# A change to a kernel

A Trainium2 kernel in Tile. Each change is traced through the code before it is run; then its result is given, and at the end why.

## The inputs

From the reference program:

~~~python
kernel_name = 'mk_adaln_d1_jaxref_r8_a389e4'
~~~

The reference program's inputs, by name, type and shape:

~~~text
L0_attn_x: float32 [16, 512, 128]
L0_attn_wq: float32 [128, 128]
L0_attn_bq: float32 [128]
L0_attn_wk: float32 [128, 128]
L0_attn_bk: float32 [128]
L0_attn_wv: float32 [128, 128]
L0_attn_bv: float32 [128]
L0_attn_wo: float32 [128, 128]
L0_attn_bo: float32 [128]
L0_ffn_gate_w: float32 [8, 128]
L0_ffn_w1: float32 [8, 128, 128]
L0_ffn_w2: float32 [8, 128, 128]
L0_ffn_w3: float32 [8, 128, 128]
L0_ffn_w1s: float32 [1, 128, 128]
L0_ffn_w2s: float32 [1, 128, 128]
L0_ffn_w3s: float32 [1, 128, 128]
L0_c: float32 [16, 128]
L0_wmod: float32 [128, 768]
~~~

## The kernel

This version passes the check below.

~~~python
import math
from contextlib import ExitStack
import numpy as np
import concourse.bass as bass
import concourse.tile as tile
from concourse import mybir
from concourse._compat import with_exitstack
F32 = mybir.dt.float32
BF16 = mybir.dt.bfloat16
I32 = mybir.dt.int32
AF = mybir.ActivationFunctionType
ALU = mybir.AluOpType
AX = mybir.AxisListType
PSUM = bass.MemoryType.PSUM
DRAM = bass.MemoryType.DRAM
P = 128
B, S, D = 16, 512, 128
H, DH, WINDOW = 16, 8, 32
E = 8
NT = S // P
QB = 64
NB = S // QB
QM = 32
KM = QM + 2 * WINDOW
U = 128
NU = S // U
G, J = 4, 4
SP = S + 2 * WINDOW
EPS = 1e-5
SCALE = DH ** -0.5
NEG = -1e30
GROUPS = (4, 4, 4, 3, 1)
MAX_T = 4 * max(GROUPS)
QUAD = 4
ROUND = 12582912.0
def quads_of(nb):
    return -(-(2 * nb * NT + E - 1) // QUAD)
MAX_R = QUAD * quads_of(max(GROUPS))
@with_exitstack
def adaln_block(ctx: ExitStack, tc: tile.TileContext, x, wq, bq, wk, bk, wv, bv, wo, bo,
                gate_w, w1, w2, w3, w1s, w2s, w3s, c, wmod, k_wide, k_onehot, out):
    nc = tc.nc
    const = ctx.enter_context(tc.tile_pool(name="const", bufs=1))
    dram = ctx.enter_context(tc.tile_pool(name="dram", bufs=1, space=DRAM))
    x_p = ctx.enter_context(tc.tile_pool(name="x", bufs=6))
    def mm(o, lhsT, rhs, start=True, stop=True):
        nc.tensor.matmul(o, lhsT, rhs, start=start, stop=stop)
    wide = const.tile([P, k_wide.shape[1]], F32, name="wide")
    nc.sync.dma_start(out=wide, in_=k_wide)
    ident = wide[:, 0:128]
    rank = wide[:, 128:136]
    head_of_row = wide[:, 136:140]
    head_of_col = wide[:, 140:652].rearrange("p (j c) -> p j c", j=4)
    upto = wide[:, 652:716].rearrange("p (e k) -> p e k", e=E)
    count = wide[:, 716:844]
    full = wide[:, 844:860]
    own_row = wide[:, 860:861]
    packed = const.tile([P, k_onehot.shape[1]], BF16, name="packed")
    nc.scalar.dma_start(out=packed, in_=k_onehot)
    ident_bf = packed[:, 0:128]
    query_of = packed[:, 128:256]
    band_m = packed[:, 256 : 256 + 3 * 4 * KM].rearrange("p (v i k) -> p v i k", v=3, i=4)
    n0 = 256 + 12 * KM
    band_w = packed[:, n0 : n0 + 2 * P].rearrange("p (h k) -> p h k", h=2)
    n0 += 2 * P
    add_w = packed[:, n0 : n0 + 3 * P].rearrange("p (v k) -> p v k", v=3)
    n0 += 3 * P
    pieces_0 = packed[:, n0 : n0 + 512]
    n0 += 512
    before = packed[:, n0 : n0 + P]
    n0 += P
    ones = packed[:, n0 : n0 + P]
    small = const.tile([28, D], F32, name="small")
    nc.scalar.dma_start(out=small[0:16, :], in_=c)
    nc.scalar.dma_start(out=small[16:24, :], in_=gate_w)
    for n, v in enumerate((bq, bk, bo, bv)):
        nc.scalar.dma_start(out=small[24 + n : 25 + n, :], in_=v.unsqueeze(0))
    once = ctx.enter_context(ExitStack())
    setup = once.enter_context(tc.tile_pool(name="setup", bufs=1))
    wmod_sb = setup.tile([P, 6 * D], F32, name="wmod_sb")
    nc.scalar.dma_start(out=wmod_sb, in_=wmod)
    w_in = []
    for n, w in enumerate((wq, wk, wv, wo)):
        t = setup.tile([P, D], F32, name=f"w_in{n}")
        nc.scalar.dma_start(out=t, in_=w)
        w_in.append(t)
    xs = {}
    def load_x(b):
        if b < B:
            xs[b] = x_p.tile([P, NT, D], F32, tag="x", name=f"x{b}")
            nc.sync.dma_start(out=xs[b], in_=x[b].rearrange("(t p) d -> p t d", p=P))
    for b in range(3):
        load_x(b)
    ws_sb = const.tile([P, 3, D], F32, name="ws_sb")
    for n, w in enumerate((w1s, w3s, w2s)):
        nc.sync.dma_start(out=ws_sb[:, n, :], in_=w[0])
    w1s_sb, w3s_sb, w2s_sb = (ws_sb[:, n, :] for n in range(3))
    experts = dram.tile([E, P, 3 * D], F32, name="experts")
    for n, w in enumerate((w1, w3, w2)):
        nc.sync.dma_start(out=experts[:, :, n * D : (n + 1) * D], in_=w)
    neg_half = const.tile([P, NT], F32, name="neg_half")
    nc.gpsimd.memset(neg_half, -0.5)
    NPC = 5
    pieces_of = []
    for n in range(NPC):
        t = const.tile([P, 4, G, 32], BF16, name=f"pieces{n}")
        nc.gpsimd.tensor_copy(t.rearrange("p i g r -> p (i g r)"), pieces_0)
        pieces_of.append(t)
    NVO = 3
    v_own_of = []
    for n in range(NVO):
        t = const.tile([P, 4, 4 * (P + DH)], F32, name=f"v_own{n}")
        nc.gpsimd.memset(t, 0.0)
        v_own_of.append(t)
    nc.scalar.activation(small[0:16, :], small[0:16, :], AF.Silu)
    wT = []
    smallT = const.tile([P, 28], F32, name="smallT")
    modT = const.tile([P, 6, B], F32, name="modT")
    with tc.tile_pool(name="setup_ps", bufs=2, space=PSUM) as pp:
        ps = pp.tile([P, 512], F32, tag="s", name="ps_small")
        nc.tensor.transpose(ps[:, 0:28], small, ident[0:28, 0:28])
        nc.vector.tensor_copy(smallT, ps[:, 0:28])
        pm = pp.tile([P, 512], F32, tag="s", name="ps_mod")
        for m in range(6):
            mm(pm[:, m * B : (m + 1) * B], wmod_sb[:, m * D : (m + 1) * D], smallT[:, 0:B])
        nc.vector.tensor_copy(modT.rearrange("p m b -> p (m b)"), pm[:, 0 : 6 * B])
        for n in range(4):
            ps = pp.tile([P, 512], F32, tag="s", name=f"ps_w{n}")
            nc.tensor.transpose(ps[:, 0:D], w_in[n], ident)
            t = const.tile([P, D], F32, name=f"wT{n}")
            nc.vector.tensor_copy(t, ps[:, 0:D])
            wT.append(t)
        ps = pp.tile([P, 512], F32, tag="s", name="ps_bo")
        mm(ps[:, 0:1], wT[3], smallT[:, 27:28])
        nc.vector.tensor_tensor(smallT[:, 26:27], ps[:, 0:1], smallT[:, 26:27], ALU.add)
        ps = pp.tile([P, 512], F32, tag="s", name="ps_rows")
        mm(ps[0:B, 0 : 3 * D], smallT[:, 0:B], wmod_sb[:, 3 * D : 6 * D])
        rows = setup.tile([B, 3, D], F32, name="rows")
        nc.vector.tensor_copy(rows.rearrange("p m d -> p (m d)"), ps[0:B, 0 : 3 * D])
    wqT, wkT, wvT, woT = wT
    gate_wT = smallT[:, 16:24]
    bq_c, bk_c, bo_c = (smallT[:, 24 + n : 25 + n] for n in range(3))
    for m in (1, 4):
        nc.vector.tensor_scalar_add(modT[:, m, :], modT[:, m, :], 1.0)
    def gate(t, shape, name):
        mag = setup.tile(shape, F32, name=f"mag_{name}")
        nc.vector.scalar_tensor_tensor(mag, t, -1.0, t, ALU.mult, ALU.max)
        nc.vector.tensor_scalar_max(mag, mag, 0.25)
        sign = setup.tile(shape, F32, name=f"sign_{name}")
        nc.vector.tensor_scalar(sign, t, 0.0, 2.0, ALU.is_ge, ALU.mult)
        nc.vector.scalar_tensor_tensor(t, sign, -1.0, mag, ALU.add, ALU.mult)
    gate(modT[:, 2, :], [P, B], "cols")
    nc.vector.tensor_scalar_add(rows[:, 1, :], rows[:, 1, :], 1.0)
    gate(rows[:, 2, :], [B, D], "rows")
    mod_rows = dram.tile([B, 3, D], F32, name="mod_rows")
    nc.sync.dma_start(out=mod_rows[:, :, :], in_=rows)
    def mod(m, b):
        return modT[:, m, b : b + 1]
    once.close()
    def rows_of(b, m0, m1, t):
        nc.sync.dma_start(
            out=t, in_=mod_rows[b : b + 1, m0:m1, :].rearrange("b m d -> b (m d)").to_broadcast([P, (m1 - m0) * D])
        )
    first_of = [sum(GROUPS[:g]) for g in range(len(GROUPS))]
    group_of = [g for g, nb in enumerate(GROUPS) for _ in range(nb)]
    scores = [const.tile([P, nb * NT, E], F32, name=f"scores{g}") for g, nb in enumerate(GROUPS)]
    table = [dram.tile([2 * nb * S, D], F32, name=f"table{g}") for g, nb in enumerate(GROUPS)]
    result = [dram.tile([quads_of(nb) * QUAD * P, D], F32, name=f"result{g}") for g, nb in enumerate(GROUPS)]
    with ExitStack() as c1:
        act = c1.enter_context(tc.tile_pool(name="act", bufs=2))
        wk_p = c1.enter_context(tc.tile_pool(name="wk", bufs=3))
        tiny = c1.enter_context(tc.tile_pool(name="tiny", bufs=4))
        ps_s = c1.enter_context(tc.tile_pool(name="ps_s", bufs=3, space=PSUM))
        ps_m = c1.enter_context(tc.tile_pool(name="ps_m", bufs=2, space=PSUM))
        def misc(name):
            return ps_m.tile([P, 512], F32, tag="m", name=name)
        def moments(b, name):
            stats = tiny.tile([P, NT, 6], F32, tag="stats", name=f"stats_{name}")
            mv = tiny.tile([P, NT, 2], F32, tag="mv", name=f"mv_{name}")
            for t in range(NT):
                nc.vector.bn_stats(stats[:, t, :], xs[b][:, t, :])
            for t in range(NT):
                nc.vector.bn_aggr(mv[:, t, :], stats[:, t, :])
            veps = tiny.tile([P, NT], F32, tag="veps", name=f"veps_{name}")
            rstd = tiny.tile([P, NT], F32, tag="rstd", name=f"rstd_{name}")
            nc.gpsimd.tensor_scalar_add(veps, mv[:, :, 1], EPS)
            nc.gpsimd.tensor_tensor(rstd, veps, neg_half, ALU.pow)
            return mv, rstd
        def transposed_to(ps, src):
            for t in range(NT):
                nc.tensor.transpose(ps[:, t * P : (t + 1) * P], src[:, t, :], ident)
        class Batch:
            pass
        def project(b):
            m = made[b] = Batch()
            mv, rstd = moments(b, f"a{b}")
            yield
            xn = wk_p.tile([P, NT, D], F32, tag="xn", name=f"xn_{b}", bufs=1)
            for t in range(NT):
                nc.vector.tensor_scalar(
                    xn[:, t, :], xs[b][:, t, :], mv[:, t, 0:1], rstd[:, t : t + 1],
                    ALU.subtract, ALU.mult,
                )
            yield
            m.hT = hT = act.tile([P, SP], F32, tag="hT", name=f"hT_{b}")
            m.kT = kT = act.tile([P, SP], F32, tag="kT", name=f"kT_{b}")
            for t in (hT, kT):
                nc.gpsimd.memset(t[:, 0:WINDOW], 0.0)
                nc.gpsimd.memset(t[:, SP - WINDOW : SP], 0.0)
            ps = misc(f"xnT_{b}")
            transposed_to(ps, xn)
            nc.scalar.activation(hT[:, WINDOW : WINDOW + S], ps, AF.Identity, bias=mod(0, b), scale=mod(1, b))
            yield
            ps = misc(f"q_{b}")
            mm(ps, wqT, hT[:, WINDOW : WINDOW + S])
            qT = wk_p.tile([P, S], F32, tag="qT", name=f"qT_{b}", bufs=1)
            nc.scalar.activation(qT, ps, AF.Identity, bias=bq_c)
            m.q_own = act.tile([P, S // QM, J, QM], F32, tag="q_own", name=f"q_own_{b}")
            for j in range(J):
                nc.vector.tensor_scalar_mul(
                    m.q_own[:, :, j, :], qT.rearrange("p (i q) -> p i q", q=QM), head_of_row[:, j : j + 1]
                )
            yield
            ps = misc(f"k_{b}")
            mm(ps, wkT, hT[:, WINDOW : WINDOW + S])
            nc.scalar.activation(kT[:, WINDOW : WINDOW + S], ps, AF.Identity, bias=bk_c)
        def project_v(b):
            m = made[b]
            hT = m.hT
            m.v_own = []
            for half in range(2):
                ps = misc(f"v_{b}_{half}")
                for n in range(4):
                    i = half * 4 + n
                    mm(ps[:, n * D : (n + 1) * D], hT[:, i * QB : i * QB + P], wvT)
                t = v_own_of[(2 * b + half) % NVO]
                nc.vector.tensor_copy(
                    t.rearrange("p n (j c) -> p n j c", j=J)[:, :, :, 0:P]
                    .rearrange("p n j (g c) -> p n j g c", g=G)[:, :, :, :, 0:DH],
                    ps.rearrange("p (n g j c) -> p n j g c", n=4, g=G, j=J),
                )
                m.v_own += [t[:, n, 0 : 4 * P].rearrange("p (j c) -> p j c", j=J) for n in range(4)]
                yield
        def edge(u):
            return 0 if u == 0 else 2 if u == NU - 1 else 1
        n_steps = [0]
        def score_banks(name):
            t = [ps_s.tile([P, 2, 512], F32, tag="s", name=f"{name}_{n}") for n in range(2)]
            return t, [t[g // 2][:, g % 2, :] for g in range(G)]
        def row_max(b, u, kT, q_own):
            neg = tiny.tile([P, 4, G], F32, tag="neg", name=f"neg_{b}_{u}")
            tiles, bank = score_banks(f"s_{b}_{u}")
            for g in range(G):
                r = slice(32 * g, 32 * g + 32)
                mm(bank[g][:, 0 : 4 * KM], query_of[r], band_m[r, edge(u)].rearrange("p i k -> p (i k)"),
                   stop=False)
            for i in range(4):
                n = 4 * u + i
                for g in range(G):
                    r = slice(32 * g, 32 * g + 32)
                    mm(bank[g][:, i * KM : (i + 1) * KM], q_own[r, n].rearrange("p j q -> p (j q)"),
                       kT[r, n * QM : n * QM + KM], start=False, stop=i == 3)
            for n in range(2):
                nc.vector.tensor_reduce(
                    neg[:, :, 2 * n : 2 * n + 2].rearrange("p i g -> p g i"),
                    tiles[n][:, :, 0 : 4 * KM].rearrange("p g (i k) -> p g i k", i=4),
                    AX.X, ALU.max, negate=True,
                )
            pieces = pieces_of[(b * NU + u) % NPC]
            for n in range(3):
                nc.gpsimd.tensor_copy(pieces[:, :, :, n], neg)
                if n < 2:
                    nc.gpsimd.tensor_tensor(neg, neg, pieces[:, :, :, n], ALU.subtract)
            return pieces
        def shifts(b, u, pieces):
            ps = misc(f"neg_{b}_{u}")
            for i in range(4):
                mm(ps[:, i * P : (i + 1) * P], pieces[:, i].rearrange("p g r -> p (g r)"), ident_bf)
            sh = wk_p.tile([P, 512], BF16, tag="sh", name=f"sh_{b}_{u}")
            nc.scalar.copy(sh, ps)
            return sh
        def weights(b, u, kT, q_own, sh):
            tiles, bank = score_banks(f"t_{b}_{u}")
            rows = [slice(32 * g, 32 * g + 32) for g in range(G)]
            for h in range(2):
                for g in range(G):
                    mm(bank[g].rearrange("p (a h c) -> p a h c", a=2, h=2)[:, :, h, :],
                       band_w[rows[g], h, :], query_of[rows[g]].unsqueeze(1).to_broadcast([32, 2, P]),
                       start=h == 0, stop=False)
            for a in range(2):
                for g in range(G):
                    k0 = (2 * u + a) * QB
                    mm(bank[g][:, a * 256 : (a + 1) * 256], kT[rows[g], k0 : k0 + P],
                       q_own[rows[g], 4 * u + 2 * a : 4 * u + 2 * a + 2].rearrange("p h j q -> p (h j q)"),
                       start=False, stop=False)
            for g in range(G):
                mm(bank[g], add_w[rows[g], edge(u), :], sh[rows[g]], start=False)
            w = wk_p.tile([P, G, 512], F32, tag="w", name=f"w_{b}_{u}", bufs=2)
            for n in range(2):
                nc.scalar.activation(w[:, 2 * n : 2 * n + 2, :], tiles[n], AF.Exp, scale=SCALE)
            return w
        def average(b, u, w, v_own, oT):
            ps = misc(f"o_{b}_{u}")
            w = w.rearrange("p g (a h j q) -> p g a h j q", a=2, h=2, j=J)
            for n in range(2):
                for a in range(2):
                    for j in range(J):
                        for g in range(G):
                            r = slice(32 * g, 32 * g + 32)
                            c0 = (n * 2 + a) * QB
                            mm(ps[r, c0 : c0 + QB],
                               head_of_col[:, j, 0:32] if n else v_own[2 * u + a][:, j, r],
                               w[:, g, a, :, j, :], start=j == 0, stop=j == J - 1)
                if n == 0:
                    yield
            rec = tiny.tile([P, U], F32, tag="rec", name=f"rec_{b}_{u}")
            nc.vector.reciprocal(rec, ps[:, U : 2 * U])
            nc.vector.tensor_tensor(oT[:, u * U : (u + 1) * U], ps[:, 0:U], rec, ALU.mult)
        def finish(b, oT):
            ps = misc(f"y_{b}")
            mm(ps, woT, oT)
            y = wk_p.tile([P, S], F32, tag="y", name=f"y_{b}", bufs=2)
            nc.vector.tensor_scalar(y, ps, bo_c, mod(2, b), ALU.add, ALU.mult)
            yield
            ps = misc(f"yT_{b}")
            for t in range(NT):
                nc.tensor.transpose(ps[:, t * P : (t + 1) * P], y[:, t * P : (t + 1) * P], ident)
            flat = xs[b].rearrange("p t d -> p (t d)")
            nc.vector.tensor_tensor(flat, ps, flat, ALU.add)
            mv, rstd = moments(b, f"f{b}")
            mb = wk_p.tile([P, 3, D], F32, tag="mb", name=f"mb_{b}", bufs=2)
            rows_of(b, 0, 3, mb.rearrange("p m d -> p (m d)"))
            yield
            h2 = wk_p.tile([P, NT, D], F32, tag="h2", name=f"h2_{b}", bufs=5)
            h2_of[b] = h2
            for t in range(NT):
                nc.vector.scalar_tensor_tensor(
                    h2[:, t, :], xs[b][:, t, :], mv[:, t, 0:1], mb[:, 1, :], ALU.subtract, ALU.mult
                )
            for t in range(NT):
                nc.vector.scalar_tensor_tensor(
                    h2[:, t, :], h2[:, t, :], rstd[:, t : t + 1], mb[:, 0, :], ALU.mult, ALU.add
                )
            yield
            ps = misc(f"h2T_{b}")
            transposed_to(ps, h2)
            h2T = wk_p.tile([P, S], F32, tag="h2T", name=f"h2T_{b}", bufs=2)
            nc.scalar.copy(h2T, ps)
            yield
            ps = misc(f"lg_{b}")
            for t in range(NT):
                mm(ps[:, t * E : (t + 1) * E], h2T[:, t * P : (t + 1) * P], gate_wT)
            n = b - first_of[group_of[b]]
            nc.scalar.copy(
                scores[group_of[b]][:, n * NT : (n + 1) * NT, :].rearrange("p t e -> p (t e)"),
                ps[:, 0 : NT * E],
            )
            yield
            h = gated(f"sh_{b}", lambda o, w: mm(o, w, h2T), w1s_sb, w3s_sb)
            yield
            ps = misc(f"ys_{b}")
            for t in range(NT):
                mm(ps[:, t * D : (t + 1) * D], h[:, t * P : (t + 1) * P], w2s_sb)
            y = wk_p.tile([P, S], F32, tag="y", name=f"ysg_{b}", bufs=2)
            nc.vector.tensor_tensor(
                y.rearrange("p (t d) -> p t d", d=D), ps.rearrange("p (t d) -> p t d", d=D),
                mb[:, 2, :].unsqueeze(1).to_broadcast([P, NT, D]), ALU.mult,
            )
            nc.vector.tensor_tensor(flat, flat, y, ALU.add)
            nc.sync.dma_start(out=out[b].rearrange("(t p) d -> p t d", p=P), in_=xs[b])
            yield
        h2_of = {}
        def gated(name, both, w_silu, w_mul):
            t = ps_s.tile([P, 2, 512], F32, tag="s", name=f"uv_{name}")
            both(t[:, 0, :], w_silu)
            both(t[:, 1, :], w_mul)
            a = wk_p.tile([P, 512], F32, tag="g", name=f"g_{name}", bufs=2)
            nc.scalar.activation(a, t[:, 0, :], AF.Tanh, scale=0.5)
            nc.vector.scalar_tensor_tensor(a, a, 1.0, t[:, 0, :], ALU.add, ALU.mult)
            h = wk_p.tile([P, 512], F32, tag="h", name=f"h_{name}", bufs=2)
            nc.vector.scalar_tensor_tensor(h, a, 0.5, t[:, 1, :], ALU.mult, ALU.mult)
            return h
        def route(g):
            nb, b0 = GROUPS[g], first_of[g]
            n, nr, n_e = nb * NT, quads_of(nb) * QUAD, 4 * nb
            sc = scores[g]
            def new(tag, shape, dtype=F32, bufs=1):
                most = math.prod({"n": MAX_T, "r": MAX_R}.get(k, k) for k in shape)
                shape = [{"n": n, "r": nr}.get(k, k) for k in shape]
                t = tiny.tile([P, most], dtype, tag=tag, name=f"{tag}_{g}", bufs=bufs)[:, 0 : math.prod(shape)]
                if len(shape) == 1:
                    return t
                names = "abc"[: len(shape)]
                return t.rearrange(
                    f"p ({' '.join(names)}) -> p {' '.join(names)}", **{x: k for x, k in zip(names[1:], shape[1:])}
                )
            def bc(t):
                return t.unsqueeze(2).to_broadcast([P, n, E])
            r = sorts[g] = Batch()
            r.top = new("r_top", [2, "n"])
            def best(p, k):
                m = r.top[:, k, :]
                nc.vector.tensor_reduce(m, p, AX.X, ALU.max)
                eq = new("r_eq", ["n", E])
                nc.vector.tensor_tensor(eq, p, bc(m), ALU.is_equal)
                nc.vector.tensor_tensor(eq, eq, rank.unsqueeze(1).to_broadcast([P, n, E]), ALU.mult)
                first = new("r_first", ["n"])
                nc.vector.tensor_reduce(first, eq, AX.X, ALU.max)
                one = new(f"r_one{k}", ["n", E])
                nc.vector.tensor_tensor(one, eq, bc(first), ALU.is_equal)
                return one
            m = new("r_m", ["n"])
            nc.vector.tensor_reduce(m, sc, AX.X, ALU.max)
            nc.vector.tensor_tensor(sc, sc, bc(m), ALU.subtract)
            nc.scalar.activation(sc, sc, AF.Exp)
            yield
            tot = new("r_tot", ["n"])
            nc.vector.tensor_reduce(tot, sc, AX.X, ALU.add)
            nc.vector.reciprocal(tot, tot)
            nc.vector.tensor_tensor(sc, sc, bc(tot), ALU.mult)
            one = [best(sc, 0)]
            yield
            rest = new("r_rest", ["n", E])
            nc.vector.scalar_tensor_tensor(rest, one[0], -2.0, sc, ALU.mult, ALU.add)
            one.append(best(rest, 1))
            mk = new("r_mk", ["n", E], BF16)
            nc.vector.tensor_tensor(mk, one[0], one[1], ALU.add)
            cnt = new("r_cnt", [E])
            nc.vector.tensor_reduce(cnt, mk.rearrange("p n e -> p e n"), AX.X, ALU.add)
            cnt_b = new("r_cntb", [E], BF16)
            nc.vector.tensor_copy(cnt_b, cnt)
            for bb in range(nb):
                for k in range(2):
                    rows = wk_p.tile([P, NT, D], F32, tag="rows", name=f"rows_{b0 + bb}_{k}", bufs=2)
                    nc.gpsimd.tensor_tensor(
                        rows, h2_of[b0 + bb],
                        r.top[:, k, bb * NT : (bb + 1) * NT].unsqueeze(2).to_broadcast([P, NT, D]), ALU.mult,
                    )
                    nc.sync.dma_start(
                        out=table[g].rearrange("(k n p) d -> p k n d", k=2, p=P)[:, k, bb * NT : (bb + 1) * NT, :],
                        in_=rows,
                    )
            yield
            ps = misc(f"rk_{g}")
            mm(ps[:, 0 : n * E], before, mk.rearrange("p n e -> p (n e)"), stop=n == 1)
            for k in range(1, n):
                mm(ps[:, k * E : n * E], ones, mk[:, 0 : n - k].rearrange("p n e -> p (n e)"), start=False, stop=k == n - 1)
            mm(ps[:, 256 : 256 + E], ones, cnt_b)
            cmp_ = new("r_cmp", [E, 16])[:, :, 0:n_e]
            nc.vector.tensor_tensor(
                cmp_, ps[:, 256 : 256 + E].unsqueeze(2).to_broadcast([P, E, n_e]),
                full[:, 0:n_e].unsqueeze(1).to_broadcast([P, E, n_e]), ALU.is_gt,
            )
            tiles = new("r_tiles", [E])
            nc.vector.tensor_reduce(tiles, cmp_, AX.X, ALU.add)
            sq = new("r_sq", [E, E])
            nc.vector.tensor_tensor(sq, upto, tiles.unsqueeze(1).to_broadcast([P, E, E]), ALU.mult)
            ends = new("r_ends", [E])
            nc.vector.tensor_reduce(ends, sq, AX.X, ALU.add)
            start = new("r_start", [E])
            nc.vector.tensor_tensor(start, ends, tiles, ALU.subtract)
            slot = new("r_slot", ["n", E])
            nc.vector.scalar_tensor_tensor(
                slot, start.unsqueeze(1).to_broadcast([P, n, E]), float(P),
                ps[:, 0 : n * E].rearrange("p (n e) -> p n e", e=E), ALU.mult, ALU.add,
            )
            yield
            pos = new("r_pos", [2, "n"])
            for k in range(2):
                nc.vector.tensor_tensor(one[k], one[k], slot, ALU.mult)
                nc.vector.tensor_reduce(pos[:, k, :], one[k], AX.X, ALU.add)
            r.pos = new("r_posi", [2, "n"], I32, bufs=3)
            nc.vector.tensor_copy(r.pos, pos)
            tile_ = new("r_tile", [2, "n"])
            nc.vector.tensor_scalar(tile_, pos, 1.0 / P, 0.5 / P - 0.5, ALU.mult, ALU.add)
            nc.vector.tensor_scalar_add(tile_, tile_, ROUND)
            nc.vector.tensor_scalar_add(tile_, tile_, -ROUND)
            row = new("r_row", [2, "n"])
            nc.vector.scalar_tensor_tensor(row, tile_, -float(P), pos, ALU.mult, ALU.add)
            past = new("r_past", ["r", E - 1])
            nc.vector.tensor_tensor(
                past, ends[:, 0 : E - 1].unsqueeze(1).to_broadcast([P, nr, E - 1]),
                count[:, 0:nr].unsqueeze(2).to_broadcast([P, nr, E - 1]), ALU.is_le,
            )
            expert = new("r_expert", ["r"])
            nc.vector.tensor_reduce(expert, past, AX.X, ALU.add)
            r.expert = new("r_experti", ["r"], I32, bufs=3)
            nc.vector.tensor_copy(r.expert, expert)
            yield
            tile_ = tile_.rearrange("p k n -> p (k n)")
            row = row.rearrange("p k n -> p (k n)")
            source = new("r_source", [2, "r"])
            C = 8
            for k0 in range(0, 2 * n, C):
                at = tile_[:, k0 : k0 + C].unsqueeze(2).to_broadcast([P, C, nr])
                number = new("r_number", [C, 2, "r"], BF16, bufs=2)
                nc.vector.tensor_tensor(
                    number[:, :, 0, :], at, count[:, 0:nr].unsqueeze(1).to_broadcast([P, C, nr]), ALU.is_equal
                )
                nc.vector.tensor_scalar_mul(number[:, :, 1, :], number[:, :, 0, :], own_row)
                nc.vector.tensor_tensor(
                    number[:, :, 0, :], number[:, :, 0, :],
                    count[:, k0 : k0 + C].unsqueeze(2).to_broadcast([P, C, nr]), ALU.mult,
                )
                at_row = new("r_at_row", [C, P], BF16, bufs=2)
                nc.vector.tensor_tensor(
                    at_row, row[:, k0 : k0 + C].unsqueeze(2).to_broadcast([P, C, P]),
                    count.unsqueeze(1).to_broadcast([P, C, P]), ALU.is_equal,
                )
                yield
                ps = misc(f"inv_{g}_{k0}")
                for k in range(C):
                    mm(ps[:, 0 : 2 * nr], at_row[:, k, :], number[:, k].rearrange("p t r -> p (t r)"),
                       start=k == 0, stop=k == C - 1)
                flat = source.rearrange("p t r -> p (t r)")
                if k0 == 0:
                    nc.vector.tensor_copy(flat, ps[:, 0 : 2 * nr])
                else:
                    nc.vector.tensor_tensor(flat, ps[:, 0 : 2 * nr], flat, ALU.add)
            r.source = new("r_sourcei", ["r"], I32, bufs=3)
            nc.vector.scalar_tensor_tensor(r.source, source[:, 0], float(P), source[:, 1], ALU.mult, ALU.add)
        sorts = {}
        def fetch_rows(g, q):
            r = sorts[g]
            x = wk_p.tile([P, QUAD, D], F32, tag="xg", name=f"xg_{g}_{q}", bufs=3)
            for k in range(QUAD):
                s = q * QUAD + k
                nc.gpsimd.indirect_dma_start(
                    out=x[:, k, :], out_offset=None, in_=table[g][:, :],
                    in_offset=bass.IndirectOffsetOnAxis(ap=r.source[:, s : s + 1], axis=0),
                )
            return x
        def fetch_weights(g, q):
            w = wk_p.tile([P, QUAD, 3 * D], F32, tag="wg", name=f"wg_{g}_{q}", bufs=3)
            for k in range(QUAD):
                s = q * QUAD + k
                e = nc.sync.value_load(sorts[g].expert[0:1, s : s + 1], min_val=0, max_val=E - 1)
                nc.sync.dma_start(out=w[:, k, :], in_=experts[bass.ds(e, 1)].rearrange("e p c -> p (e c)"))
            return w
        def turned(g, q, x):
            ps = misc(f"xT_{g}_{q}")
            transposed_to(ps, x)
            xT = wk_p.tile([P, 512], F32, tag="xT", name=f"xT_{g}_{q}", bufs=2)
            nc.scalar.copy(xT, ps)
            return xT
        def hidden(g, q, xT, w):
            def both(o, n):
                for k in range(QUAD):
                    mm(o[:, k * P : (k + 1) * P], w[:, k, n * D : (n + 1) * D], xT[:, k * P : (k + 1) * P])
            return gated(f"{g}_{q}", both, 0, 1)
        def outcome(g, q, h, w):
            ps = misc(f"ye_{g}_{q}")
            for k in range(QUAD):
                mm(ps[:, k * D : (k + 1) * D], h[:, k * P : (k + 1) * P], w[:, k, 2 * D : 3 * D])
            y = wk_p.tile([P, QUAD, D], F32, tag="ye", name=f"ye_{g}_{q}", bufs=2)
            nc.vector.tensor_copy(y.rearrange("p k d -> p (k d)"), ps)
            nc.sync.dma_start(
                out=result[g].rearrange("(t p) d -> p t d", p=P)[:, q * QUAD : (q + 1) * QUAD, :], in_=y
            )
        def combine(g):
            r = sorts[g]
            late = None
            def add():
                if late is not None:
                    b, ys, gb, xb = late
                    nc.vector.tensor_tensor(ys[0], ys[0], ys[1], ALU.add)
                    nc.vector.tensor_tensor(ys[0], ys[0], gb.unsqueeze(1).to_broadcast([P, NT, D]), ALU.mult)
                    nc.vector.tensor_tensor(ys[0], ys[0], xb, ALU.add)
                    nc.sync.dma_start(out=out[b].rearrange("(t p) d -> p t d", p=P), in_=ys[0])
            for b in range(first_of[g], first_of[g] + GROUPS[g]):
                ys = []
                for k in range(2):
                    y = wk_p.tile([P, NT, D], F32, tag="yg", name=f"yg_{b}_{k}", bufs=4)
                    for t in range(NT):
                        s = (b - first_of[g]) * NT + t
                        nc.gpsimd.indirect_dma_start(
                            out=y[:, t, :], out_offset=None, in_=result[g][:, :],
                            in_offset=bass.IndirectOffsetOnAxis(ap=r.pos[:, k, s : s + 1], axis=0),
                        )
                    ys.append(y)
                    if k == 0:
                        yield
                add()
                gb = wk_p.tile([P, D], F32, tag="gb", name=f"gb_{b}", bufs=2)
                rows_of(b, 2, 3, gb)
                xb = wk_p.tile([P, NT, D], F32, tag="xb", name=f"xb_{b}", bufs=2)
                nc.sync.dma_start(out=xb, in_=out[b].rearrange("(t p) d -> p t d", p=P))
                late = b, ys, gb, xb
                yield
            yield
            add()
        FETCH = 2
        stream = [(g, q) for g, nb in enumerate(GROUPS) for q in range(quads_of(nb))]
        fetched, in_a, in_b, combines = [], [], [], []
        n_fetched, n_done, n_sorted = [0], [0], [0]
        def fetch_some():
            while n_fetched[0] < len(stream) and len(fetched) < FETCH:
                g, q = stream[n_fetched[0]]
                if g >= n_sorted[0]:
                    return
                fetched.append((g, q, fetch_rows(g, q)))
                n_fetched[0] += 1
        def beat_c():
            if in_b:
                g, q, h, w = in_b.pop(0)
                outcome(g, q, h, w)
                n_done[0] += 1
                if q == quads_of(GROUPS[g]) - 1:
                    combines.append(combine(g))
        def beat_b():
            if in_a:
                g, q, xT, w = in_a.pop(0)
                in_b.append((g, q, hidden(g, q, xT, w), w))
        def beat_a():
            if fetched:
                g, q, x = fetched.pop(0)
                in_a.append((g, q, turned(g, q, x), fetch_weights(g, q)))
            fetch_some()
        def combining():
            while combines:
                if next(combines[0], 0) is None:
                    return
                combines.pop(0)
        def routing():
            for g in routes:
                if next(routes[g], 0) is None:
                    return
                if n_sorted[0] == g:
                    n_sorted[0] += 1
                    fetch_some()
                    return
        AHEAD = 3
        steps = [(b, u) for b in range(B) for u in range(NU)]
        made, maxima = {}, {}
        projects, values, finishes, routes = {}, {}, {}, {}
        def projecting(b):
            if b < B:
                if b not in projects:
                    projects[b] = project(b)
                    values[b] = project_v(b)
                next(projects[b], None)
        def projecting_v(b):
            if b < B:
                next(values[b], None)
        def finishing(b):
            if 0 <= b < B and b in finishes:
                next(finishes[b], None)
        def finished(b):
            if 0 <= b < B and group_of[b] not in routes and b == first_of[group_of[b]] + GROUPS[group_of[b]] - 1:
                routes[group_of[b]] = route(group_of[b])
        places = {
            (0, 0): [lambda b: load_x(b + 3), lambda b: finishing(b - 2), lambda b: finished(b - 2),
                     lambda b: projecting(b + 2), lambda b: routing()],
            (0, 1): [lambda b: finishing(b - 2)],
            (0, 2): [lambda b: routing(), lambda b: combining()],
            (1, 0): [lambda b: beat_c(), lambda b: finishing(b - 1), lambda b: projecting_v(b + 1),
                     lambda b: projecting(b + 2), lambda b: routing()],
            (1, 1): [lambda b: beat_b()],
            (1, 2): [lambda b: routing(), lambda b: combining()],
            (1, 3): [lambda b: projecting(b + 2), lambda b: beat_a()],
            (2, 0): [lambda b: beat_c(), lambda b: finishing(b - 1), lambda b: finishing(b - 2),
                     lambda b: routing()],
            (2, 1): [lambda b: beat_b()],
            (2, 2): [lambda b: routing(), lambda b: combining()],
            (2, 3): [lambda b: projecting(b + 2), lambda b: beat_a()],
            (3, 0): [lambda b: beat_c(), lambda b: projecting_v(b + 1), lambda b: finishing(b - 1),
                     lambda b: routing()],
            (3, 1): [lambda b: beat_b()],
            (3, 2): [lambda b: routing(), lambda b: combining()],
            (3, 3): [lambda b: projecting(b + 2), lambda b: finishing(b - 1), lambda b: beat_a()],
        }
        def between(b, u, n):
            for f in places.get((u, n), []):
                f(b)
        def look_ahead(n):
            if n < len(steps):
                b, u = steps[n]
                maxima[b, u] = row_max(b, u, made[b].kT, made[b].q_own)
        def transposed(n):
            if n < len(steps):
                maxima[steps[n]] = shifts(*steps[n], maxima[steps[n]])
        with tc.manual_schedule():
            for _ in range(5):
                projecting(0)
            for n in range(AHEAD):
                look_ahead(n)
            for _ in range(2):
                projecting_v(0)
            for _ in range(5):
                projecting(1)
            transposed(0)
            pending = None
            for n in range(len(steps) + 1):
                b, u = steps[n] if n < len(steps) else (B, 0)
                if b < B:
                    m = made[b]
                    if u == 0:
                        m.oT = act.tile([P, S], F32, tag="oT", name=f"oT_{b}")
                    w = weights(b, u, m.kT, m.q_own, maxima.pop((b, u)))
                between(b, u, 0)
                part = average(*pending) if pending is not None else iter(())
                next(part, None)
                transposed(n + 1)
                between(b, u, 1)
                look_ahead(n + AHEAD)
                between(b, u, 2)
                next(part, None)
                if pending is not None and pending[1] == NU - 1:
                    finishes[pending[0]] = finish(pending[0], pending[4])
                between(b, u, 3)
                if b < B:
                    pending = (b, u, w, m.v_own, m.oT)
            for k in range(200):
                for b in (B - 2, B - 1):
                    finishing(b)
                    if k == 4:
                        finished(b)
                beat_c()
                beat_b()
                beat_a()
                routing()
                combining()
            assert n_done[0] == len(stream) and not combines
def _constants():
    import ml_dtypes
    p = np.arange(P)
    head_of_row = (p[:, None] % 32) // DH == np.arange(J)
    rank = np.broadcast_to(8.0 - np.arange(E), (P, E))
    head_of_col = (np.arange(D) % 32) // DH == np.arange(4)[:, None]
    wide = np.concatenate(
        [
            np.eye(P),
            rank,
            head_of_row,
            np.broadcast_to(head_of_col.reshape(1, -1), (P, 4 * D)),
            np.broadcast_to(np.tril(np.ones((E, E))).reshape(1, -1), (P, E * E)),
            np.broadcast_to(np.arange(P), (P, P)),
            np.broadcast_to(np.arange(16) * P, (P, 16)),
            p[:, None],
        ],
        1,
    ).astype(np.float32)
    query_of = p[:, None] % 32 == p % 32
    q, k = p[:, None] % 32, np.arange(KM)
    near = (k >= q) & (k <= q + 2 * WINDOW)
    band_m = np.broadcast_to(near[:, None, None, :], (P, 3, 4, KM)).copy()
    band_m[:, 0, 0] &= k >= WINDOW
    band_m[:, 2, 3] &= k < QM + WINDOW
    q, k = np.arange(QB)[:, None], p
    near = (k >= q) & (k <= q + 2 * WINDOW)
    band_w = np.tile(np.where(near, 0.0, NEG).reshape(2, 32, P).transpose(1, 0, 2), (G, 1, 1))
    add_w = np.zeros((G, 32, 3, P))
    add_w[:, 0:3] = 1.0
    add_w[:, 3, 0] = np.where(k < WINDOW, NEG, 0.0)
    add_w[:, 4, 2] = np.where(k >= P - WINDOW, NEG, 0.0)
    pieces_0 = np.zeros((P, 4, G, 32))
    pieces_0[:, 0:2, :, 3] = 1.0
    pieces_0[:, 2:4, :, 4] = 1.0
    packed = np.concatenate(
        [
            np.eye(P),
            query_of,
            np.where(band_m, 0.0, NEG).reshape(P, -1),
            band_w.reshape(P, -1),
            add_w.reshape(P, -1),
            pieces_0.reshape(P, -1),
            np.triu(np.ones((P, P)), 1),
            np.ones((P, P)),
        ],
        1,
    ).astype(ml_dtypes.bfloat16)
    return np.ascontiguousarray(wide), np.ascontiguousarray(packed)
_INS = ["L0_attn_x", "L0_attn_wq", "L0_attn_bq", "L0_attn_wk", "L0_attn_bk", "L0_attn_wv",
        "L0_attn_bv", "L0_attn_wo", "L0_attn_bo", "L0_ffn_gate_w", "L0_ffn_w1", "L0_ffn_w2",
        "L0_ffn_w3", "L0_ffn_w1s", "L0_ffn_w2s", "L0_ffn_w3s", "L0_c", "L0_wmod"]
def kernel(**inputs):
    import concourse.bacc as _bacc
    from concourse.bass_utils import run_bass_kernel_spmd as _run
    nc = _bacc.Bacc("TRN2", target_bir_lowering=False, num_devices=1)
    arrays, args = {}, []
    given = [(n, inputs[n]) for n in _INS]
    given += zip(("k_wide", "k_onehot"), _constants())
    for name, a in given:
        a = np.ascontiguousarray(a)
        arrays[f"in_{name}_dram"] = a
        args.append(
            nc.dram_tensor(f"in_{name}_dram", a.shape, mybir.dt.from_np(a.dtype), kind="ExternalInput").ap()
        )
    args.append(nc.dram_tensor("out_0_dram", (B, S, D), F32, kind="ExternalOutput").ap())
    with tile.TileContext(nc) as tc:
        adaln_block(tc, *args)
    r = _run(nc, [arrays], core_ids=[0])
    return r.results[0]["out_0_dram"]
~~~

## The check

Each version is built for the chip and then run in the instruction-level simulator with its race detector on. The run must end, and the outputs must be finite and agree with the reference within bounds. A version can fail by a data race, a semaphore race, a deadlock, NaN or inf, wrong values, a read of memory that it has not written, or a refusal by the build. The simulator fills memory that was never written with NaN and refuses most reads of bytes that still belong to an earlier tile. Tile gives a tile its slot at its first write; tiles of one tag take their slots in the order in which the code first writes them, while other ready work may be reordered; a deadlock over slots is found when the kernel is built.

## Change 1, to the kernel above

~~~diff
--- before.py
+++ after.py
@@ -183,9 +183,19 @@
                 nc.vector.bn_aggr(mv[:, t, :], stats[:, t, :])
             veps = tiny.tile([P, NT], F32, tag="veps", name=f"veps_{name}")
             rstd = tiny.tile([P, NT], F32, tag="rstd", name=f"rstd_{name}")
+            shift = tiny.tile([P, NT], F32, tag="shift", name=f"shift_{name}")
             nc.gpsimd.tensor_scalar_add(veps, mv[:, :, 1], EPS)
             nc.gpsimd.tensor_tensor(rstd, veps, neg_half, ALU.pow)
-            return mv, rstd
+            nc.gpsimd.tensor_scalar_mul(shift, mv[:, :, 0], -1.0)
+            nc.gpsimd.tensor_tensor(shift, shift, rstd, ALU.mult)
+            return rstd, shift
+        def normalized(b, name, rstd, shift):
+            xn = wk_p.tile([P, NT, D], F32, tag="xn", name=f"xn_{name}", bufs=2)
+            for t in range(NT):
+                nc.scalar.activation(
+                    xn[:, t, :], xs[b][:, t, :], AF.Identity, bias=shift[:, t : t + 1], scale=rstd[:, t : t + 1]
+                )
+            return xn
         def transposed_to(ps, src):
             for t in range(NT):
                 nc.tensor.transpose(ps[:, t * P : (t + 1) * P], src[:, t, :], ident)
@@ -193,14 +203,9 @@
             pass
         def project(b):
             m = made[b] = Batch()
-            mv, rstd = moments(b, f"a{b}")
-            yield
-            xn = wk_p.tile([P, NT, D], F32, tag="xn", name=f"xn_{b}", bufs=1)
-            for t in range(NT):
-                nc.vector.tensor_scalar(
-                    xn[:, t, :], xs[b][:, t, :], mv[:, t, 0:1], rstd[:, t : t + 1],
-                    ALU.subtract, ALU.mult,
-                )
+            stat = moments(b, f"a{b}")
+            yield
+            xn = normalized(b, f"a{b}", *stat)
             yield
             m.hT = hT = act.tile([P, SP], F32, tag="hT", name=f"hT_{b}")
             m.kT = kT = act.tile([P, SP], F32, tag="kT", name=f"kT_{b}")
@@ -234,7 +239,7 @@
                     i = half * 4 + n
                     mm(ps[:, n * D : (n + 1) * D], hT[:, i * QB : i * QB + P], wvT)
                 t = v_own_of[(2 * b + half) % NVO]
-                nc.vector.tensor_copy(
+                nc.scalar.copy(
                     t.rearrange("p n (j c) -> p n j c", j=J)[:, :, :, 0:P]
                     .rearrange("p n j (g c) -> p n j g c", g=G)[:, :, :, :, 0:DH],
                     ps.rearrange("p (n g j c) -> p n j g c", n=4, g=G, j=J),
@@ -327,20 +332,14 @@
                 nc.tensor.transpose(ps[:, t * P : (t + 1) * P], y[:, t * P : (t + 1) * P], ident)
             flat = xs[b].rearrange("p t d -> p (t d)")
             nc.vector.tensor_tensor(flat, ps, flat, ALU.add)
-            mv, rstd = moments(b, f"f{b}")
+            stat = moments(b, f"f{b}")
             mb = wk_p.tile([P, 3, D], F32, tag="mb", name=f"mb_{b}", bufs=2)
             rows_of(b, 0, 3, mb.rearrange("p m d -> p (m d)"))
             yield
-            h2 = wk_p.tile([P, NT, D], F32, tag="h2", name=f"h2_{b}", bufs=5)
-            h2_of[b] = h2
-            for t in range(NT):
-                nc.vector.scalar_tensor_tensor(
-                    h2[:, t, :], xs[b][:, t, :], mv[:, t, 0:1], mb[:, 1, :], ALU.subtract, ALU.mult
-                )
-            for t in range(NT):
-                nc.vector.scalar_tensor_tensor(
-                    h2[:, t, :], h2[:, t, :], rstd[:, t : t + 1], mb[:, 0, :], ALU.mult, ALU.add
-                )
+            xn = normalized(b, f"f{b}", *stat)
+            h2 = h2_of[b] = wk_p.tile([P, NT, D], F32, tag="h2", name=f"h2_{b}", bufs=5)
+            for m, op in ((1, ALU.mult), (0, ALU.add)):
+                nc.vector.tensor_tensor(h2, xn if m else h2, mb[:, m, :].unsqueeze(1).to_broadcast([P, NT, D]), op)
             yield
             ps = misc(f"h2T_{b}")
             transposed_to(ps, h2)
@@ -531,7 +530,7 @@
                 )
             return x
         def fetch_weights(g, q):
-            w = wk_p.tile([P, QUAD, 3 * D], F32, tag="wg", name=f"wg_{g}_{q}", bufs=3)
+            w = wk_p.tile([P, QUAD, 3 * D], F32, tag="wg", name=f"wg_{g}_{q}", bufs=4)
             for k in range(QUAD):
                 s = q * QUAD + k
                 e = nc.sync.value_load(sorts[g].expert[0:1, s : s + 1], min_val=0, max_val=E - 1)
@@ -553,20 +552,22 @@
             for k in range(QUAD):
                 mm(ps[:, k * D : (k + 1) * D], h[:, k * P : (k + 1) * P], w[:, k, 2 * D : 3 * D])
             y = wk_p.tile([P, QUAD, D], F32, tag="ye", name=f"ye_{g}_{q}", bufs=2)
-            nc.vector.tensor_copy(y.rearrange("p k d -> p (k d)"), ps)
-            nc.sync.dma_start(
+            nc.scalar.copy(y.rearrange("p k d -> p (k d)"), ps)
+            nc.scalar.dma_start(
                 out=result[g].rearrange("(t p) d -> p t d", p=P)[:, q * QUAD : (q + 1) * QUAD, :], in_=y
             )
         def combine(g):
             r = sorts[g]
-            late = None
+            late = sent = None
             def add():
-                if late is not None:
-                    b, ys, gb, xb = late
-                    nc.vector.tensor_tensor(ys[0], ys[0], ys[1], ALU.add)
-                    nc.vector.tensor_tensor(ys[0], ys[0], gb.unsqueeze(1).to_broadcast([P, NT, D]), ALU.mult)
-                    nc.vector.tensor_tensor(ys[0], ys[0], xb, ALU.add)
-                    nc.sync.dma_start(out=out[b].rearrange("(t p) d -> p t d", p=P), in_=ys[0])
+                b, ys, gb, xb = late
+                nc.gpsimd.tensor_tensor(ys[0], ys[0], ys[1], ALU.add)
+                nc.vector.tensor_tensor(ys[0], ys[0], gb.unsqueeze(1).to_broadcast([P, NT, D]), ALU.mult)
+                nc.vector.tensor_tensor(ys[0], ys[0], xb, ALU.add)
+                return b, ys[0]
+            def send():
+                b, y = sent
+                nc.sync.dma_start(out=out[b].rearrange("(t p) d -> p t d", p=P), in_=y)
             for b in range(first_of[g], first_of[g] + GROUPS[g]):
                 ys = []
                 for k in range(2):
@@ -579,16 +580,21 @@
                         )
                     ys.append(y)
                     if k == 0:
+                        if sent:
+                            send()
                         yield
-                add()
+                sent = add() if late else None
                 gb = wk_p.tile([P, D], F32, tag="gb", name=f"gb_{b}", bufs=2)
                 rows_of(b, 2, 3, gb)
                 xb = wk_p.tile([P, NT, D], F32, tag="xb", name=f"xb_{b}", bufs=2)
                 nc.sync.dma_start(out=xb, in_=out[b].rearrange("(t p) d -> p t d", p=P))
                 late = b, ys, gb, xb
                 yield
-            yield
-            add()
+            if sent:
+                send()
+            sent = add()
+            yield
+            send()
         FETCH = 2
         stream = [(g, q) for g, nb in enumerate(GROUPS) for q in range(quads_of(nb))]
         fetched, in_a, in_b, combines = [], [], [], []
@@ -598,7 +604,7 @@
                 g, q = stream[n_fetched[0]]
                 if g >= n_sorted[0]:
                     return
-                fetched.append((g, q, fetch_rows(g, q)))
+                fetched.append((g, q, fetch_rows(g, q), fetch_weights(g, q)))
                 n_fetched[0] += 1
         def beat_c():
             if in_b:
@@ -613,8 +619,8 @@
                 in_b.append((g, q, hidden(g, q, xT, w), w))
         def beat_a():
             if fetched:
-                g, q, x = fetched.pop(0)
-                in_a.append((g, q, turned(g, q, x), fetch_weights(g, q)))
+                g, q, x, w = fetched.pop(0)
+                in_a.append((g, q, turned(g, q, x), w))
             fetch_some()
         def combining():
             while combines:
@@ -649,29 +655,28 @@
             if 0 <= b < B and group_of[b] not in routes and b == first_of[group_of[b]] + GROUPS[group_of[b]] - 1:
                 routes[group_of[b]] = route(group_of[b])
         places = {
-            (0, 0): [lambda b: load_x(b + 3), lambda b: finishing(b - 2), lambda b: finished(b - 2),
-                     lambda b: projecting(b + 2), lambda b: routing()],
+            (0, 0): [lambda b: load_x(b + 3), lambda b: projecting(b + 2)],
             (0, 1): [lambda b: finishing(b - 2)],
-            (0, 2): [lambda b: routing(), lambda b: combining()],
-            (1, 0): [lambda b: beat_c(), lambda b: finishing(b - 1), lambda b: projecting_v(b + 1),
-                     lambda b: projecting(b + 2), lambda b: routing()],
+            (0, 2): [lambda b: combining()],
+            (0, 3): [lambda b: projecting(b + 2)],
+            (1, 0): [lambda b: beat_c(), lambda b: finishing(b - 1), lambda b: projecting_v(b + 1)],
             (1, 1): [lambda b: beat_b()],
-            (1, 2): [lambda b: routing(), lambda b: combining()],
-            (1, 3): [lambda b: projecting(b + 2), lambda b: beat_a()],
-            (2, 0): [lambda b: beat_c(), lambda b: finishing(b - 1), lambda b: finishing(b - 2),
-                     lambda b: routing()],
+            (1, 2): [lambda b: combining()],
+            (1, 3): [lambda b: projecting(b + 2), lambda b: beat_a(), lambda b: finishing(b - 1)],
+            (2, 0): [lambda b: beat_c(), lambda b: finishing(b - 2)],
             (2, 1): [lambda b: beat_b()],
-            (2, 2): [lambda b: routing(), lambda b: combining()],
+            (2, 2): [lambda b: finishing(b - 1), lambda b: combining()],
             (2, 3): [lambda b: projecting(b + 2), lambda b: beat_a()],
-            (3, 0): [lambda b: beat_c(), lambda b: projecting_v(b + 1), lambda b: finishing(b - 1),
-                     lambda b: routing()],
+            (3, 0): [lambda b: beat_c(), lambda b: finishing(b - 1), lambda b: projecting_v(b + 1)],
             (3, 1): [lambda b: beat_b()],
-            (3, 2): [lambda b: routing(), lambda b: combining()],
-            (3, 3): [lambda b: projecting(b + 2), lambda b: finishing(b - 1), lambda b: beat_a()],
+            (3, 2): [lambda b: combining()],
+            (3, 3): [lambda b: projecting(b + 2), lambda b: beat_a(), lambda b: finishing(b - 1),
+                     lambda b: finished(b - 1)],
         }
         def between(b, u, n):
             for f in places.get((u, n), []):
                 f(b)
+            routing()
         def look_ahead(n):
             if n < len(steps):
                 b, u = steps[n]
@@ -715,9 +720,11 @@
                     finishing(b)
                     if k == 4:
                         finished(b)
-                beat_c()
-                beat_b()
                 beat_a()
+                if len(in_a) > 1 or not fetched:
+                    beat_b()
+                if len(in_b) > 1 or not in_a:
+                    beat_c()
                 routing()
                 combining()
             assert n_done[0] == len(stream) and not combines
~~~

### Trace

1. Hunks in order.
   - `moments` gains tag `shift` (`tiny`, bufs=4) and returns `rstd, shift`. New `normalized` writes tag `xn` with bufs=2 (was 1) on ScalarE.
   - `project` uses it.
   - `project_v` evacuates PSUM into `v_own_of` with `nc.scalar.copy`.
   - `finish` builds `h2` from `xn` and `mb` with two `tensor_tensor`.
   - `fetch_weights`: tag `wg` bufs 3 to 4.
   - `outcome`: ScalarE copy, and the store goes on the ACT queue.
   - `combine`: the first add moves to GpSimd, the store is delayed by `send`.
   - `fetch_some` also fetches weights, and `beat_a` unpacks four items.
   - `places` is rearranged, with `routing()` at the end of each `between`.
   - The drain loop runs a, then b, then c.

2. Arithmetic of `normalized`. `scale=rstd`, `bias=shift`, `shift = -mean*rstd`, so the result is (x-mean)*rstd. Both are [128,1] pointer operands, which the Trainium skill's ScalarE page allows. In `finish`, `m=1` multiplies by `mb[:,1]` (1 was added to that row in setup) and `m=0` adds `mb[:,0]`. That is the old formula in another order. Closed by `nc.vector.tensor_tensor(h2, xn if m else h2, ...)`.

3. Generator counts.
   - `project` needs five calls: (0,0), (0,3), (1,3), (2,3), (3,3).
   - `finish` of batch b needs seven: at batch b+1 (1,0), (1,3), (2,2), (3,0), (3,3), then at b+2 (0,1), (2,0).
   - `scores` is written on the fifth call, and `finished(b - 1)` stands after it in the (3,3) list.
   - In the drain, batch 15 makes its fifth call at k=4, where `finished` is called.
   - The counts agree.

4. `combine`, nb=4. Batch 0 sets `late`; batch 1 adds 0; batch 2 sends 0 after its k=0 gathers and adds 1; batch 3 sends 1 and adds 2. The tail sends 2, adds 3, yields, sends 3. With nb=1 the tail adds and sends once. `yg` has four slots; when batch 2's first tile is written, `ys[1]` of batch 0 was already read by its add. Each batch is sent exactly once, and the GpSimd add touches only SBUF.

5. `wg` slots. In the main loop, at a fetch `in_b` holds 1, `in_a` 1 and `fetched` 2: four tiles, four slots. In the drain group 3 is sorted at k=3; at k=6 `beat_a` makes `in_a` 2 and fetches again while `in_b` holds 1, so five are wanted. The oldest tile's last read is the `outcome` of the same k, after the fetch in the code. Does that outcome need the waiting load? It needs `h`, an older `w`, a `misc` tile, a ScalarE copy and a store that is now on ACT. Nothing there passes through the new tile. No cycle is shown.

6. Order around `kT`. At (b,1,3) the memsets of `kT(b+2)` want the slot of `kT(b)`, still read by `weights(b,3)`. `finish` now traces moments after them and uses the result at (2,2). If GpSimd kept trace order, a blocked memset could hold up `rstd`, then `xn`, then `misc`. `rstd` does not depend on `kT`, so a scheduler that lets ready work pass has no cycle. What `manual_schedule` fixes is not printed; this stays a lesser doubt.

7. ScalarE copy in `project_v`. The input has free dims n, j, g, c with strides 128, 8, 32, 1: four free dims that do not merge. Output n and j merge (544 = 4*136). The SBUF page speaks of a 4-D layout for operands; the Trainium skill does not say whether ACTIVATE takes all four. Left open.

8. Space. Growth is `xn` 2048, `wg` 6144 and `shift` 64 (128 with padding) bytes per partition. The existing total can be formed, so it is added up.
   - `const`: `wide` 861*4 = 3444; `packed` 2816*2 = 5632; `small` 512; `ws_sb` 1536; `neg_half` 16; `pieces` 5*1024 = 5120; `v_own` 3*8704 = 26112; `smallT` 112; `modT` 384; `wT` 2048; `scores` 3*512+384+128 = 2048. Sum 46964.
   - `x`: 6*2048 = 12288.
   - `act`: 2*(2304+2304+8192+2048) = 29696.
   - `setup` is closed by `once.close()` and not counted.

9. `wk` after the change: xn 4096, qT 2048, sh 3072, w 16384, y 4096, mb 3072, h2 10240, h2T 4096, g 4096, h 4096, rows 4096, xg 6144, wg 24576, xT 4096, ye 4096, yg 8192, gb 1024, xb 4096. Sum 111616.

10. `tiny`.
    - Statistics, with 16-byte tiles padded to 32: stats 384, mv 128, veps 128, rstd 128, shift 128, neg 256, rec 2048. Sum 3200.
    - Routing, with MAX_T 16 and MAX_R 40: top 128, eq 512, first 64, one0 and one1 1024, m 64, tot 64, rest 512, mk 256, cnt and cntb 64, cmp 512, tiles 32, sq 256, ends and start 64, slot 512, pos 128, posi 384, tile 128, row 128, past 1120, expert 160, experti 480, source 320, number 2560, at_row 4096, sourcei 480. Sum 14048.
    - `tiny` is 17248.

11. Total: 46964 + 12288 + 29696 + 111616 + 17248 = 217812 bytes. The Trainium skill's SBUF page gives 224 KiB active less 16 KiB of descriptor scratch, about 208 KiB = 212992 bytes. The total is 4820 bytes over. Before the change it is 217812 - 2048 - 6144 - 128 = 209492, which fits with 3500 bytes spare, so the model agrees with the passing version. All these pools are open together inside `with ExitStack() as c1`, after `const` and `x`. The diff drops no tile, so nothing pays for the 8 KiB. `wg` alone exceeds the spare room.

12. Remaining places: `fetch_weights` reads `r.expert`, written in `route` before it ends, and `n_sorted` gates it. The ACT-queue store into `result` is on a DRAM tile whose gathers are tracked. Neither gives a fault.

13. Weighing. The space overrun does not depend on any schedule and is met at the build. The slot order in steps 5 and 6 and the operand shape in step 7 are only possible faults. The forecast is a build refusal for lack of SBUF; the main uncertainty is whether the limit really stands at 208 KiB.

Verdict before the run: the build refuses it (chance of passing: 24 in 100).

### Result

The version was refused by the build.

~~~text
ValueError: Not enough space for pool "tiny" with 16.84375 kb per partition, max_allocated=0 in MemoryType.SB. There was 11.9375 kb per partition left
  Pool allocated at kernel.py:172
  line 798, in kernel: adaln_block(tc, *args)
~~~

## Trying a fix

Step 8 with its sums in 10 and 11 found this: `tiny` wants 16.84375 kb, the 17248 bytes summed, against 11.9375 kb, 12224 bytes. The shortfall is 5024 bytes, so three spare 2048-byte buffers must go: one each of `xg`, `xb` and `r_at_row`.

~~~diff
--- before.py
+++ after.py
@@ -502,5 +502,5 @@
                     count[:, k0 : k0 + C].unsqueeze(2).to_broadcast([P, C, nr]), ALU.mult,
                 )
-                at_row = new("r_at_row", [C, P], BF16, bufs=2)
+                at_row = new("r_at_row", [C, P], BF16, bufs=1)
                 nc.vector.tensor_tensor(
                     at_row, row[:, k0 : k0 + C].unsqueeze(2).to_broadcast([P, C, P]),
@@ -522,5 +522,5 @@
         def fetch_rows(g, q):
             r = sorts[g]
-            x = wk_p.tile([P, QUAD, D], F32, tag="xg", name=f"xg_{g}_{q}", bufs=3)
+            x = wk_p.tile([P, QUAD, D], F32, tag="xg", name=f"xg_{g}_{q}", bufs=2)
             for k in range(QUAD):
                 s = q * QUAD + k
@@ -587,5 +587,5 @@
                 gb = wk_p.tile([P, D], F32, tag="gb", name=f"gb_{b}", bufs=2)
                 rows_of(b, 2, 3, gb)
-                xb = wk_p.tile([P, NT, D], F32, tag="xb", name=f"xb_{b}", bufs=2)
+                xb = wk_p.tile([P, NT, D], F32, tag="xb", name=f"xb_{b}", bufs=1)
                 nc.sync.dma_start(out=xb, in_=out[b].rearrange("(t p) d -> p t d", p=P))
                 late = b, ys, gb, xb
~~~

The three cuts free 6144 bytes, which leaves 1120 spare. Each buffer's last reader is traced before the next write: `turned` before the fetch, `add` before the next `xb`, the `inv` matmuls before the next `at_row`. The cuts thus need no release from later code. Hidden faults remain possible: five `wg` tiles are wanted in the drain, and the ScalarE copy in `project_v` has four free dims. Chance of passing: 73 in 100.

The patched version deadlocked.

~~~text
DeadlockException: Deadlock detected!
Tile kT_7_3948 (needed by I-3951, InstMemset from kernel.py::213) is waiting for a slot of tag 'kT' of pool 'act' (bufs=2); all of that tag's slots are held by kT_5_2507, kT_6_3155.
Tile wg_0_4_4921 (needed by I-4931, InstDMACopy from kernel.py::537) is waiting for a slot of tag 'wg' of pool 'wk' (bufs=4); all of that tag's slots are held by wg_0_0_4059, wg_0_1_4113, wg_0_2_4296, wg_0_3_4517.
If the tiles on a line above must be live at the same time, raise bufs= for their tag or give some of them another tag.
  line 797, in kernel: with tile.TileContext(nc) as tc:
~~~

### A second try, on top of the first

The first fault is gone: every pool now fits. A deadlock that it hid shows. `kT_7` is first written by the GpSimd memsets of `project(7)` at (5,1,3), while `kT_5` is held until `weights(5,3)`. The change sorts group 0 at (5,2,0), on its tenth `routing()` call, so its first gathers stand behind those memsets, and `beat_a` at (5,2,3) puts the transposes of those rows before `weights(5,3)`. Likely each engine keeps its traced order here; then the cycle closes. The moments of `finish`, now consumed at (2,2), also stand behind the memsets. `wg_0_4` only follows, since the outcome of `wg_0_0` comes later. The first write of `kT` must come after `weights(b,3)`. The fifth part of `project`, at (3,3), does, and costs no space, unlike a third `kT` buffer of 2304 bytes against 1120 spare.

~~~diff
--- before.py
+++ after.py
@@ -209,8 +209,6 @@
             yield
             m.hT = hT = act.tile([P, SP], F32, tag="hT", name=f"hT_{b}")
-            m.kT = kT = act.tile([P, SP], F32, tag="kT", name=f"kT_{b}")
-            for t in (hT, kT):
-                nc.gpsimd.memset(t[:, 0:WINDOW], 0.0)
-                nc.gpsimd.memset(t[:, SP - WINDOW : SP], 0.0)
+            nc.gpsimd.memset(hT[:, 0:WINDOW], 0.0)
+            nc.gpsimd.memset(hT[:, SP - WINDOW : SP], 0.0)
             ps = misc(f"xnT_{b}")
             transposed_to(ps, xn)
@@ -227,4 +225,7 @@
                 )
             yield
+            m.kT = kT = act.tile([P, SP], F32, tag="kT", name=f"kT_{b}")
+            nc.gpsimd.memset(kT[:, 0:WINDOW], 0.0)
+            nc.gpsimd.memset(kT[:, SP - WINDOW : SP], 0.0)
             ps = misc(f"k_{b}")
             mm(ps, wkT, hT[:, WINDOW : WINDOW + S])
~~~

At (3,3) all reads of `kT(b)` are already traced, and `row_max` first reads `kT(b+2)` at (b+1,1), so no release lies ahead. `q_own` is still written at (2,3) before `weights(b,3)`, but on VectorE, and the PE work between them needs nothing queued behind it. The fifth `wg` tile of the drain waits for an outcome that needs nothing from the sync queue after it. A hidden fault in the ScalarE copy of `project_v` remains possible. Chance of passing: 77 in 100.

The patched version passed the check.

The run confirms the three cuts and the later `kT` write together. The three cuts without the later write got past the space error and deadlocked; no single cut, and not the later write, was tested alone, and the patched version was not run on a chip. The patch cures both faults and gives up the overlap of the second `xb` and `r_at_row` buffers and the third `xg`. "must go" and "must come after" are too strong: other buffers, or a third `kT` with more cuts, would do too. `q_own` keeps the same early write.

## Why change 1 failed

The rule for space: every open pool pays `bufs` slots of the largest tile of each tag, and `tiny` gets what the pools opened before it leave. The kernel before the change had 3296 bytes to spare, which its three slots of `wg` and one of `xn` protected.

The rule for the second fault: where each engine keeps its traced order, a first write that waits for a slot holds back what its engine has queued behind it. The slot's last reader must therefore not need that queued work. That each engine keeps its traced order under `manual_schedule` is not printed; the deadlock and its cure agree with it.

Before the change the memsets of `kT(b+2)` stood at (b,1,3) as well. Group 0 was then sorted on the tenth `routing()` call at (6,0,2), so its first gathers stood before the memsets of that batch. Rows fetched at (b,1,3) behind them were transposed at (b,3,3) at the earliest, and the moments of `finish` were used at (b,3,0), both after `weights(b,3)`. The new `places` and the `routing()` in each `between` removed that protection.

On a chip. The build refuses this version, so no program exists and nothing reaches a chip.

The trace in hindsight. The forecast of a build refusal for lack of SBUF was right; steps 8 to 11 decided it, and step 10's total for `tiny` is exact.

Step 11 is false in its two margins. "4820 bytes over" is 5024 by the message, and "3500 bytes spare" is 8320 - 5024 = 3296. The gap is 204 bytes. Step 8's unpadded `wide`, `neg_half` and `smallT` give 12 + 16 + 16 = 44 of it; the other 160 are not placed by the printed code.

Step 6 named the right memsets and the right wait, and made too little of them. It followed only `rstd` and left out the gathers of group 0, which the earlier sorting moved behind the same memsets. The second run met that deadlock.

Step 5's doubt is settled for the check: the patched version keeps four `wg` slots and the drain order, and passes. So is step 7's: the patched version keeps `nc.scalar.copy` in `project_v`, and the build took it.

To carry over. When a change raises `bufs` or adds a tag in a kernel near the SBUF limit, add every open pool in padded bytes per partition against about 208 KiB, and compare the growth with the room the passing version left. When a change moves calls, look at each first write that waits for a reader traced later, and check that nothing queued behind it on its engine is needed before that reader.
